# A change to a kernel

A Trainium2 kernel in raw Bass. Each change is traced through the code before it is run; then its result is given, and at the end why.

## The inputs

From the reference program:

~~~python
kernel_name = 'mk_xattn_ffn_d2_seqx_r8_48dc53'
~~~

The reference program's inputs, by name, type and shape:

~~~text
x: float32 [32, 100, 256]
ctx_2048: float32 [32, 1444, 256]
mask_BxSxS2_ff0: float32 [32, 100, 1444]
L0_xattn_Wq: float32 [256, 256]
L0_xattn_bq: float32 [256]
L0_xattn_Wk: float32 [256, 256]
L0_xattn_bk: float32 [256]
L0_xattn_Wv: float32 [256, 256]
L0_xattn_bv: float32 [256]
L0_xattn_Wo: float32 [256, 256]
L0_xattn_bo: float32 [256]
L0_ffn_lut: float32 [16]
L0_ffn_gate_idx: int32 [688, 256]
L0_ffn_up_idx: int32 [688, 256]
L0_ffn_down_idx: int32 [256, 688]
L1_xattn_wq: float32 [256, 256]
L1_xattn_bq: float32 [256]
L1_xattn_wk: float32 [256, 256]
L1_xattn_bk: float32 [256]
L1_xattn_wv: float32 [256, 256]
L1_xattn_bv: float32 [256]
L1_xattn_wo: float32 [256, 256]
L1_xattn_bo: float32 [256]
L1_ffn_Wr: float32 [256, 12]
L1_ffn_br: float32 [12]
L1_ffn_w1: float32 [12, 256, 640]
L1_ffn_b1: float32 [12, 640]
L1_ffn_w2: float32 [12, 640, 256]
L1_ffn_b2: float32 [12, 256]
L1_ffn_Wp1: float32 [256, 128]
L1_ffn_bp1: float32 [128]
L1_ffn_Wp2: float32 [128, 1]
L1_ffn_bp2: float32 [1]
~~~

## The kernel

This version passes the check below. Parts that the changes do not touch are left out, as marked.

~~~python
from contextlib import ExitStack
import numpy as np
import concourse.bass as bass
from concourse import mybir
F32 = mybir.dt.float32
BF16 = mybir.dt.bfloat16
I32 = mybir.dt.int32
ALU = mybir.AluOpType
ACT = mybir.ActivationFunctionType
AX = mybir.AxisListType
B, S, D = 32, 100, 256
T = 1444
KT = -(-T // 128)
TP = KT * 128
LAST = T - (KT - 1) * 128
H, HD = 16, 16
NP = H // 2
INTER, IT = 688, 6
LUT = 16
E, HID, HT = 12, 640, 5
TOPK = 3
EPS_LN, EPS_Q = 1e-5, 1e-8
MAGIC = 1.5 * 2.0 ** 23
G = NP * KT // 2
TERMS = [(k, *p) for k in range(2) for p in ((0, 0), (0, 1), (1, 0))]
SPLITS = {22 + 6 * (i // 2) + 2 * (i % 2): i for i in range(6)}
LAG = 3
VW = 2 * HD + 1
MC = 482
NB1 = B - 1
LAST_IT = B - 2
FIRST = 3
CHUNK = {g: i for i, g in enumerate((0, 3, 5, 8, 10, 13, 16, 19, 22, 25, 28, 31))}
HALF_END = 41
K_IN = 19
M_MAIN = 16
SIDE_UNITS = (28, 36)
def pieces(l, side):
    at = {g: [] for g in range(G)}
    if side:
        for u in range(24):
            at[K_IN + u * (HALF_END - K_IN) // 24].append(u)
        for u in range(24, SIDE_UNITS[l]):
            at[HALF_END + (u - 24) * (G - HALF_END) // max(SIDE_UNITS[l] - 24, 1)].append(u)
    else:
        n = 48 - SIDE_UNITS[l]
        for i in range(n):
            at[i * M_MAIN // n].append(SIDE_UNITS[l] + i)
    return at
FOLD_1, TURN_1 = M_MAIN, 17
FOLD_0, TURN_0 = HALF_END, 43
MASK_AT = (6, 17, 37)
FFN_AT = (19, 22, 25)
UNITS = [[pieces(l, side) for side in range(2)] for l in range(2)]
def wait(eng, sem, value):
    if isinstance(value, int) and value <= 0:
        return
    eng.wait_ge(sem, value)
def exists(b):
    return not isinstance(b, int) or 0 <= b < B
def before(layer, b):
    if not isinstance(b, int):
        return (1, b - 2) if layer == 0 else (0, b + 1)
    if layer == 0:
        return (1, b - 2) if b >= 2 else ((0, b - 1) if b == 1 else None)
    return (0, b + 1) if b < NB1 else (1, b - 1)
def count_before(layer, b, per, k):
    p = before(layer, b)
    return (0, 0) if p is None else (p[0], p[1] * per + k + 1)
class Link:
    def __init__(self, eng, sem, per, b, k=0):
        self.eng, self.sem, self.per, self.b, self.k, self.first = eng, sem, per, b, k, k
    def ready(self):
        if self.k > self.first:
            self.eng.wait_ge(self.sem, self.b * self.per + self.k)
    def __call__(self, step):
        self.ready()
        step().then_inc(self.sem, 1)
        self.k += 1
    def end(self):
        assert self.k == self.per, (self.k, self.per)
def build(nc, a, out):
    with ExitStack() as ctx:
        def sem(name):
            return ctx.enter_context(nc.semaphore(name))
        def sems(name):
            return [sem(f"{name}_l{i}") for i in range(2)]
        program(nc, a, out, ctx, sem, sems)
def program(nc, a, out, ctx, sem, sems):
    def sb(stack, name, shape, dt):
        return stack.enter_context(nc.sbuf_tensor(name, shape, dt))
    x2_dram = nc.dram_tensor("x2_dram", (B, S, D), F32, kind="Internal").ap()
    x3_dram = nc.dram_tensor("x3_dram", (B, S, D), F32, kind="Internal").ap()
# ... lines 94 to 96 left out
    bank = [ctx.enter_context(nc.psum_tensor(f"bank{i}", [128, 512], F32)) for i in range(8)]
    p1 = ExitStack()
    ctx_t = sb(p1, "ctx_t", [128, 2, TP], F32)
    c_parts = sb(p1, "c_parts", [128, 2, 2, TP], BF16)
    k_parts = sb(p1, "k_parts", [128, 2, 2, TP], BF16)
    khat = [sb(p1, f"khat{i}", [128, NP, TP], BF16) for i in range(2)]
# ... lines 103 to 113 left out
    mask_abs = sb(p1, "mask_abs", [S, 3], F32)
    mask_any = sb(p1, "mask_any", [1, 1], F32)
    mask_flag = sb(p1, "mask_flag", [1, 1], I32)
    ones_col = sb(p1, "ones_col", [128, 1], F32)
# ... lines 118 to 146 left out
    x3 = sb(p1, "x3", [S, D], F32)
    rec = sb(p1, "rec", [S, NP, 2], F32)
    o_n = sb(p1, "o_n", [S, D], F32)
    y = sb(p1, "y", [S, D], F32)
    t1 = sb(p1, "t1", [S, D], F32)
    q_nat = sb(p1, "q_nat", [S, D], F32)
    q_int = sb(p1, "q_int", [S, D], BF16)
    amax = sb(p1, "amax", [S, 1], F32)
    s_q = sb(p1, "s_q", [S, 1], F32)
    rs_q = sb(p1, "rs_q", [S, 1], F32)
    yT = sb(p1, "yT", [128, 2, S], F32)
    qT = sb(p1, "qT", [128, 2, S], BF16)
    ex = sb(p1, "ex", [128, 2, S], F32)
    ex1 = sb(p1, "ex1", [128, 2, S], F32)
    hg = sb(p1, "hg", [128, 2, S], F32)
    hbuf = sb(p1, "hbuf", [128, IT, S], F32)
    w_nat, w_t = (k_parts[:, i, :, 0:1024].bitcast(F32).rearrange("p m (k c) -> p m k c", k=2) for i in range(2))
    w_int = k_parts[:, 0, :, 1024:1536].rearrange("p m (k c) -> p m k c", k=2)
    w_amax = sb(p1, "w_amax", [128, 4], F32)
    w_s = sb(p1, "w_s", [128, 4], F32)
    w_rs = sb(p1, "w_rs", [128, 4], F32)
    w_sb = sb(p1, "w_sb", [128, 4, S], F32)
    p1.close()
    p2 = ctx.enter_context(ExitStack())
    X = sb(p2, "X", [S, B, D], F32)
    Y = sb(p2, "Y", [S, B, D], F32)
    acc = sb(p2, "acc", [S, B, D], F32)
    YT = sb(p2, "YT", [128, 2, B * S], F32)
    w1 = [sb(p2, f"w1_{i}", [128, 2, HID], F32) for i in range(2)]
    w2 = [sb(p2, f"w2_{i}", [128, HT, D], F32) for i in range(2)]
    b1 = [sb(p2, f"b1_{i}", [128, HT], F32) for i in range(2)]
    g_e = [sb(p2, f"g_e{i}", [S, B], F32) for i in range(2)]
    hid = [sb(p2, f"hid{i}", [128, HT, 4 * S], F32) for i in range(2)]
    wr = sb(p2, "wr", [128, 2, E], F32)
# ... lines 181 to 198 left out
    top = sb(p2, "top", [S, TOPK, B], F32)
# ... lines 200 to 223 left out
    chk_in, chk_abs, flag_mm, flag_ready = (sem(n) for n in ("chk_in", "chk_abs", "flag_mm", "flag_ready"))
    k_hi, k_mm, kv_lo = sems("kv_hi"), sems("kv_mm"), sems("kv_lo")
    khat_ready = sems("khat_ready")
# ... lines 227 to 230 left out
    m_split = [sems(f"max_split{h}") for h in range(2)]
# ... lines 232 to 242 left out
    cp = {k: sem(f"cp_{k}") for k in steps}
    dv = {k: sem(f"dv_{k}") for k in ("y1", "h0", "h1", "h2", "x1", "x2", "q1i", "q1n", "q1lo", "o1i", "x3", "y0", "q0n", "q0lo")}
# ... lines 245 to 257 left out
    sc_bank, mx_bank, o_bank, kv_bank, ch = bank[0:2], bank[2:4], bank[4:6], bank[6], bank[7]
    chb = ch[:, :].bitcast(BF16)
    def rows(ap, n):
        return ap.partition_broadcast(n)
    def group(g):
        return g // (KT // 2), 2 * (g % (KT // 2))
# ... lines 264 to 270 left out
    def _(sp):
        def hold(sem, value):
            wait(sp, sem, value)
            if not isinstance(value, int):
                sp.sem_inc(tick, 1)
        n = [0]
        def w(dst, src):
            n[0] += 1
            sp.dma_start(dst, src).then_inc(attn_weights, 16)
# ... lines 280 to 297 left out
        assert n[0] == N_DMA
        def load_ctx(l, b):
            pl, v = count_before(l, b, 6, 5)
            hold(c_lo[pl], v)
            src = a["ctxT"][b].rearrange("(k p) t -> p k t", p=128)
            sp.dma_start(ctx_t[:, :, 0:T], src).then_inc(ctx_ready[l], 16)
            sp.dma_start(ctx_t[:, :, T:TP], src[:, :, 0:TP - T]).then_inc(ctx_ready[l], 16)
        def load_qhat(l, b):
            hold(dv["q0lo" if l == 0 else "q1lo"], b + 1)
            hold(sc_done[l], b * G)
            if isinstance(b, int) and b == 0:
                sp.wait_ge(const_ready, N_CONST)
            for s in range(2):
                for r, part in enumerate((0, 0, 1)):
                    p = 64 * s + HD * r
                    sp.dma_start(qhat[l][p:p + HD, :, s, :], q_parts[l][:, s, part, :]).then_inc(qhat_ready[l], 16)
                p = 64 * s + 3 * HD
                sp.dma_start(qhat[l][p:p + 3, :, s, :], zeros3[:, :, :]).then_inc(qhat_ready[l], 16)
        def load_khat(l, b):
            for s in range(2):
                hold(kv_lo[l], b * 12 + 3 * s + 3)
                if s == 0:
                    hold(sc_done[l], b * G)
                    if isinstance(b, int) and b == 0:
                        sp.wait_ge(const_ready, N_CONST)
                        sp.wait_ge(lut_done, 1)
                for r, part in enumerate((0, 1, 0)):
                    p = 64 * s + HD * r
                    sp.dma_start(khat[l][p:p + HD, :, :], k_parts[:, s, part, :]).then_inc(khat_ready[l], 16)
        def load_max(l, b, h):
            hold(m_split[h][l], b + 1)
            hold(m_mm[l], b * 48 + 24 * (h + 1))
            for s in range(2):
                p = 64 * s + 3 * HD
                sp.dma_start(qhat[l][p:p + 3, 4 * h:4 * h + 4, s, :],
                             m_parts[h][12 * s:12 * s + 12, :]).then_inc(m_rows[h][l], 16)
        def slot_a(b):
            side, post, prep = b - 1, b - 2, b + 1
            if exists(side):
                load_qhat(1, side)
            if exists(prep):
# ... lines 339 to 354 left out
            if exists(b):
                load_max(0, b, 1)
            if exists(side):
                load_max(1, side, 0)
        def slot_b(b):
            main, side = b - 1, b + 1
            if exists(side):
                load_qhat(0, side)
            if exists(b + 2):
                hold(dv["y0"], b + 2)
                sp.dma_start(x_q[:, :], a["x"][b + 2]).then_inc(x_q_in, 16)
            if exists(b):
                load_ctx(1, b)
                hold(chk_abs, 3 * b)
                sp.dma_start(mask_chk[:, :], a["mask"][b]).then_inc(chk_in, 16)
            if exists(b - 1):
                hold(dv["x3"], b - 1)
                hold(x2_out, 16 * b)
                sp.dma_start(x2_in[:, :], x2_dram[b - 1]).then_inc(x2_in_s, 16)
            if exists(side):
                load_khat(0, side)
            if exists(main):
                load_max(1, main, 1)
            if exists(b):
                hold(dv["x2"], b + 1)
                sp.dma_start(x2_dram[b], x2[:, :]).then_inc(x2_out, 16)
            if exists(side):
                load_max(0, side, 0)
# ... lines 383 to 402 left out
        def expert(n, p):
            sp.dma_start(w1[p][:, :, :], a["w1"][n].rearrange("(k p) o -> p k o", p=128)).then_inc(w_in[p], 16)
            sp.dma_start(w2[p][:, :, :], a["w2"][n].rearrange("(k p) o -> p k o", p=128)).then_inc(w_in[p], 16)
            sp.dma_start(b1[p][:, :], a["b1"][n]).then_inc(w_in[p], 16)
# ... lines 407 to 417 left out
    def _(te):
# ... lines 419 to 429 left out
                                 w_sb[:, 2 * m + k, :], ident[:, :], start=True, stop=True)
        last.then_inc(wq_tr, 1)
        te.wait_ge(wq_ready, 2)
        def scores(l, b, g, masked):
            j, t = group(g)
            if g >= 2:
                te.wait_ge(exp_done[l], b * G + g - 1)
            else:
                pl, v = count_before(l, b, G, G - 2 + g)
                wait(te, exp_done[pl], v)
            if g == 0:
                te.wait_ge(qhat_ready[l], 16 * 8 * (b + 1))
                te.wait_ge(khat_ready[l], 16 * 6 * (b + 1))
            if g % (G // 2) == 0:
                te.wait_ge(m_rows[g // (G // 2)][l], 16 * 2 * (b + 1))
            for n in range(2):
                o = sc_bank[g % 2][:, n * 2 * S:(n + 1) * 2 * S]
                if masked:
                    te.matmul(o, mask_sb[:, (t + n) * 128:(t + n + 1) * 128], ident2[:, :], start=True, stop=False)
                last = te.matmul(o, khat[l][:, j, (t + n) * 128:(t + n + 1) * 128],
                                 qhat[l][:, j, :, :].rearrange("p s q -> p (s q)"), start=not masked, stop=True)
            last.then_inc(sc_done[l], 1)
        def values(l, b, g):
            j, t = group(g)
            te.wait_ge(res_done[l], b * G + g + 1)
            if g % (KT // 2) == 0:
                if j >= 2:
                    te.wait_ge(o_evac[l], b * NP + j - 1)
                else:
                    pl, v = count_before(l, b, NP, NP - 2 + j)
                    wait(te, o_evac[pl], v)
            pb = probs[:, g % 4, :].bitcast(BF16)
            for s in range(2):
# ... lines 463 to 472 left out
        def chunk(l, b, i, half):
            if half:
                pass
            elif i == 0:
                te.wait_ge(c_lo[l], 6 * (b + 1))
                pl, v = count_before(l, b, 12, 11)
                wait(te, kv_lo[pl], v)
            else:
                te.wait_ge(kv_lo[l], b * 12 + i)
            if i < 6:
                s, c = i // 3, i % 3
# ... lines 484 to 487 left out
                t = 2 * (i - 6) + half
                for n, (k, pw, pc) in enumerate(TERMS):
                    last = te.matmul(kv_bank[:, half * D:(half + 1) * D], c_parts[:, pc, k, t * 128:t * 128 + 128],
                                     wv[l][:, pw, k, :], start=(n == 0), stop=(n == 5))
            if half:
                last.then_inc(k_mm[l], 1)
        def maxima(l, b, u, masked):
            hu, c = u // 3, u % 3
            j, s = hu // 2, hu % 2
            n = min(MC, T - c * MC)
            if u == 0:
                te.wait_ge(qhat_ready[l], 16 * 8 * (b + 1))
                te.wait_ge(khat_ready[l], 16 * 6 * (b + 1))
                if masked:
                    te.wait_ge(mask_ready, 16 * (b + 1))
            if u >= 2:
                te.wait_ge(m_red[l], b * 48 + u - 1)
            else:
                pl, v = count_before(l, b, 48, 46 + u)
                wait(te, m_red[pl], v)
            o = mx_bank[u % 2][0:S, 0:n]
            if masked:
                te.matmul(o, ident[0:S, 0:S], mask_sb[:, c * MC:c * MC + n], start=True, stop=False)
            te.matmul(o, qhat[l][:, j, s, :], khat[l][:, j, c * MC:c * MC + n],
                      start=not masked, stop=True).then_inc(m_mm[l], 1)
        def max_turn(l, b, h):
            te.wait_ge(m_fold[h][l], b + 1)
            te.transpose(chb[0:24, 0:S], m_nat[h][:, :, :, :].rearrange("q s k j -> q (s k j)"),
                         identb[0:S, 0:S]).then_inc(m_tr[h][l], 1)
        def turn(src, key, to=None, idn=None):
            for k in range(2):
                last = te.transpose((to or ch)[:, k * S:(k + 1) * S], src[:, k * 128:k * 128 + 128],
                                    (idn or ident)[0:S, 0:S])
            last.then_inc(pe[key], 1)
        def product(xT, wt, key, n=2):
            for k in range(n):
                last = te.matmul(ch[0:S, 0:D], xT[:, k, :], wt[:, k, :], start=(k == 0), stop=(k == n - 1))
            last.then_inc(pe[key], 1)
        def chain_a(b, g):
            post, prep = b - 2, b + 1
            if exists(post):
# ... lines 529 to 533 left out
                if g == 14:
                    te.wait_ge(cp["o1T"], post + 1)
                    product(qT, wo1, "wo1")
            if exists(prep):
# ... lines 538 to 540 left out
                if g == 7:
                    te.wait_ge(cp["q0T"], prep + 1)
                    product(yT, wq0, "q0")
                if g == 9:
                    te.wait_ge(dv["q0n"], prep + 1)
                    turn(q_nat, "q0N")
        def chain_b(b, g):
# ... lines 548 to 552 left out
            if g == 9:
                te.wait_ge(cp["oT"], b + 1)
                product(yT, wo0, "wo")
            if g == 15:
                te.wait_ge(dv["y1"], b + 1)
                turn(y, "y1T")
            if g in FFN_AT:
                f = FFN_AT.index(g)
                if f == 0:
                    te.wait_ge(cp["y1T"], b + 1)
                    if isinstance(b, int) and b == 0:
                        te.wait_ge(lut_done, 1)
                else:
                    te.wait_ge(dv[f"h{f - 1}"], b + 1)
                if f == 0 and exists(b - 1):
                    te.wait_ge(m_split[1][1], b)
                for n in range(2):
                    for m, wt in enumerate((gate_w, up_w)):
                        for k in range(2):
                            last = te.matmul(ch[:, (2 * n + m) * S:(2 * n + m + 1) * S],
                                             wt[:, k, (2 * f + n) * 128:(2 * f + n + 1) * 128], yT[:, k, :],
                                             start=(k == 0), stop=(k == 1))
                last.then_inc(pe[f"ffn{f}"], 1)
            if g == 28:
                te.wait_ge(dv["h2"], b + 1)
                product(hbuf, down_w, "down", IT)
            if g == 36:
                te.wait_ge(dv["q1i"], b + 1)
                turn(q_int, "q1T", chb, identb)
            if g == 38:
                te.wait_ge(cp["q1T"], b + 1)
                product(qT, wq1, "q1")
            if g == 41:
                te.wait_ge(dv["q1n"], b + 1)
                turn(q_nat, "q1N")
            if g == 45:
                te.wait_ge(chk_abs, 3 * b + 3)
                te.wait_ge(dv["q1lo"], b + 1)
                if exists(b + 1):
                    te.wait_ge(m_split[0][0], b + 2)
                te.matmul(ch[0:1, 0:3], ones_col[0:S, :], mask_abs[:, :], start=True, stop=True).then_inc(flag_mm, 1)
        def slot(prev, main, side, chain, b, masked):
            (pl, pb), (ml, mb), (sl, sb_) = prev, main, side
            b_chain = chain is chain_b
            for g in range(G):
                if exists(mb):
                    scores(ml, mb, g, masked and ml == 1)
                if exists(sb_) and g - 1 in CHUNK:
                    chunk(sl, sb_, CHUNK[g - 1], 1)
                if exists(pb) and g < LAG:
                    values(pl, pb, G - LAG + g)
                if exists(mb) and g >= LAG:
                    values(ml, mb, g - LAG)
                for job, units in ((main, UNITS[ml][0]), (side, UNITS[sl][1])):
                    if exists(job[1]):
                        for u in units[g]:
                            maxima(*job, u, masked and job[0] == 1)
                if exists(mb) and g == TURN_1:
                    if b_chain and exists(b):
                        te.wait_ge(cp["y1T"], b + 1)
                    max_turn(ml, mb, 1)
                if exists(sb_):
                    if g in CHUNK:
                        chunk(sl, sb_, CHUNK[g], 0)
                    if g == TURN_0:
                        if b_chain and exists(b):
                            te.wait_ge(dv["q1lo"], b + 1)
                        max_turn(sl, sb_, 0)
                chain(b, g)
        def slots(b, masked):
            slot((1, b - 2), (0, b), (1, b - 1), chain_a, b, masked)
            slot((0, b), (1, b - 1), (0, b + 1), chain_b, b, masked)
        def iteration(b):
            if not exists(b - 1):
                slots(b, False)
                return
            te.wait_ge(flag_ready, b)
            te.sem_inc(tick, 1)
            flag = te.value_load(mask_flag[0:1, 0:1], min_val=0, max_val=1)
            with te.If(flag > 0):
                slots(b, True)
            with te.Else():
                slots(b, False)
# ... lines 636 to 642 left out
        for b in range(B):
            wait(te, e["yT"], b - 3)
            for k in range(2):
                last = te.transpose(bank[b % 4][:, k * S:(k + 1) * S], Y[:, b, k * 128:k * 128 + 128], ident[0:S, 0:S])
# ... lines 647 to 655 left out
        te.matmul(bank[5][0:S, 0:2 * E], onesS[:, :], cms[:, :, :].rearrange("p a e -> p (a e)"),
                  start=True, stop=True).then_inc(e["sums"], 1)
        te.wait_ge(e["gates"], 1)
        for b in range(B):
            if b % 4 == 0:
                wait(te, e["gT"], b // 4 - 1)
            last = te.transpose(bank[b // 4 % 2][0:E, (b % 4) * S:(b % 4 + 1) * S], gt[:, :, b], ident[0:S, 0:S])
            if b % 4 == 3:
                last.then_inc(e["gT_mm"], 1)
        for b in range(B):
            if b % 4 == 0:
                te.wait_ge(e["gT"], b // 4 + 1)
            if b % 2 == 0:
                wait(te, e["init"], b // 2 - 1)
            last = te.matmul(bank[6 + b // 2 % 2][0:S, (b % 2) * D:(b % 2 + 1) * D], gT[:, b, :], b2_s[:, :],
                             start=True, stop=True)
# ... lines 672 to 674 left out
        def hidden(n, p, tb):
            for i in range(HT):
                m = tb * HT + i
                wait(te, h_done, n * 40 + m - 3)
                for k in range(2):
                    last = te.matmul(bank[m % 4][:, 0:4 * S], w1[p][:, k, i * 128:i * 128 + 128],
                                     YT[:, k, tb * 4 * S:(tb + 1) * 4 * S], start=(k == 0), stop=(k == 1))
                last.then_inc(h_mm, 1)
        def back(n, p, tb):
            te.wait_ge(h_done, n * 40 + tb * HT + HT)
            for q in range(4):
                b = tb * 4 + q
                wait(te, y_acc, n * B + b - 3)
                for i in range(HT):
                    last = te.matmul(bank[4 + q][0:S, 0:D], hid[tb % 2][:, i, q * S:(q + 1) * S], w2[p][:, i, :],
                                     start=(i == 0), stop=(i == HT - 1))
                last.then_inc(y_mm, 1)
        def experts(i):
            for p in range(2):
                n = 2 * i + p
                te.wait_ge(w_in[p], 48 * (i + 1))
                for tb in range(8):
                    hidden(n, p, tb)
                    if tb:
                        back(n, p, tb - 1)
                back(n, p, 7)
# ... lines 701 to 714 left out
        te.wait_ge(e["small"], 1)
        te.matmul(bank[2][0:S, 0:B], wp2b[:, :], hp[:, :], start=True, stop=True).then_inc(e["z_mm"], 1)
    @block.scalar
    def _(ac):
        ac.wait_ge(wq_tr, 1)
        for m, dst in ((0, wq1), (1, wo1)):
            last = nc.scalar.activation(dst[:, :, :].rearrange("p c o -> p (c o)"), chb[:, m * 2 * D:(m + 1) * 2 * D], ACT.Copy)
        last.then_inc(wq_ready, 1)
        def exps(l, b, g):
            ac.wait_ge(sc_done[l], b * G + g + 1)
            if g >= 4:
                ac.wait_ge(pv_done[l], b * G + g - 3)
            else:
                pl, v = count_before(l, b, G, G - 4 + g)
                wait(ac, pv_done[pl], v)
            nc.scalar.activation(probs[:, g % 4, 0:4 * S], sc_bank[g % 2][:, 0:4 * S], ACT.Exp).then_inc(exp_done[l], 1)
        def evac(l, b, j):
            if j == 0:
                wait(ac, o_norm[l], b)
            ac.wait_ge(pv_done[l], b * G + (KT // 2) * (j + 1))
            nc.scalar.activation(o_raw[l][:, j, :, :].rearrange("p s c -> p (s c)"),
                                 o_bank[j % 2][0:S, 0:2 * VW], ACT.Copy).then_inc(o_evac[l], 1)
        def high(l, b, i):
            ac.wait_ge(k_mm[l], b * 12 + i + 1)
            if i < 6:
                s, c = i // 3, i % 3
                if c == 0:
                    pl, v = count_before(l, b, 96, 95)
                    wait(ac, khat_ready[pl], v)
                nc.scalar.activation(k_parts[:, s, 0, c * 512:c * 512 + 512], kv_bank[:, :], ACT.Identity,
                                     bias=bk[l][:, s:s + 1]).then_inc(k_hi[l], 1)
            else:
                t = 2 * (i - 6)
                wait(ac, pv_done[l], b * G)
                nc.scalar.activation(vhat[l][:, t:t + 2, :, 0:HD],
                                     kv_bank[:, :].rearrange("p (n h d) -> p n h d", n=2, h=H),
                                     ACT.Copy).then_inc(k_hi[l], 1)
        def c_high(l, b, i):
            c, k = i // 2, i % 2
            if i == 0:
                ac.wait_ge(ctx_ready[l], 32 * (b + 1))
            if k == 0:
                pl, v = count_before(l, b, 12, 7 + 2 * c)
                wait(ac, k_mm[pl], v)
            nc.scalar.activation(c_parts[:, 0, k, c * 512:c * 512 + 512], ctx_t[:, k, c * 512:c * 512 + 512],
                                 ACT.Copy).then_inc(c_hi[l], 1)
        def copy_T(key, b, dst, src=None):
            ac.wait_ge(pe[key], b + 1)
            nc.scalar.activation(dst[:, :, :].rearrange("p k q -> p (k q)"), (ch if src is None else src)[:, 0:2 * S],
                                 ACT.Copy).then_inc(cp[key], 1)
        def q_high(l, key, b):
            ac.wait_ge(pe[key], b + 1)
            wait(ac, qhat_ready[l], 16 * 8 * b)
            nc.scalar.activation(q_parts[l][:, :, 0, :], ch[:, 0:2 * S].rearrange("p (s q) -> p s q", s=2),
                                 ACT.Copy, scale=1.0 / HD ** 0.5).then_inc(cp[key], 1)
        def chain_a(b, g):
            post, prep = b - 2, b + 1
            if exists(post) and g == 13:
                copy_T("o1T", post, qT, chb)
            if exists(prep):
                if g == 6:
                    copy_T("q0T", prep, yT)
                if g == 10:
                    q_high(0, "q0N", prep)
        def chain_b(b, g):
            if not exists(b):
                return
            if g == 8:
                copy_T("oT", b, yT)
            if g == 16:
                copy_T("y1T", b, yT)
            if g - 1 in FFN_AT:
                f = FFN_AT.index(g - 1)
                ac.wait_ge(pe[f"ffn{f}"], b + 1)
                nc.scalar.activation(ex[:, :, :], ch[:, 0:4 * S].rearrange("p (n m q) -> p n m q", n=2, m=2)[:, :, 0, :],
                                     ACT.Exp, scale=-1.0).then_inc(cp[f"ffn{f}"], 1)
            if g == 37:
                copy_T("q1T", b, qT, chb)
            if g == 42:
                q_high(1, "q1N", b)
        def slot(prev, main, side, chain, b):
            (pl, pb), (ml, mb), (sl, sb_) = prev, main, side
            for g in range(G):
                if exists(mb):
                    exps(ml, mb, g)
                if exists(sb_) and g - 1 in CHUNK:
                    high(sl, sb_, CHUNK[g - 1])
                if exists(pb) and g == LAG:
                    evac(pl, pb, NP - 1)
                if exists(mb) and g >= 9 and (g - 9) % 6 == 0:
                    evac(ml, mb, (g - 9) // 6)
                chain(b, g)
                if exists(mb + 1) and g in SPLITS:
                    c_high(ml, mb + 1, SPLITS[g])
        def slot_a(b):
            slot((1, b - 2), (0, b), (1, b - 1), chain_a, b)
        def slot_b(b):
            slot((0, b), (1, b - 1), (0, b + 1), chain_b, b)
# ... lines 813 to 824 left out
        for b in range(B):
            ac.wait_ge(e["yT_mm"], b + 1)
            nc.scalar.activation(YT[:, :, b * S:(b + 1) * S], bank[b % 4][:, 0:2 * S].rearrange("p (k q) -> p k q", k=2),
                                 ACT.Copy).then_inc(e["yT"], 1)
        ac.wait_ge(e["exp_in"], 1)
        nc.scalar.activation(pr[:, :, :], lg[:, :, :], ACT.Exp).then_inc(e["exp"], 1)
        ac.wait_ge(e["exp_in"], 2)
        nc.scalar.activation(ex3[:, :, :], ew[:, :, :], ACT.Exp).then_inc(e["exp"], 1)
        for c in range(B // 4):
            ac.wait_ge(e["gT_mm"], c + 1)
            nc.scalar.activation(gT[:, 4 * c:4 * c + 4, :].rearrange("e b q -> e (b q)"), bank[c % 2][0:E, 0:4 * S],
                                 ACT.Copy).then_inc(e["gT"], 1)
        for c in range(B // 2):
            ac.wait_ge(e["init_mm"], c + 1)
            nc.scalar.activation(acc[:, 2 * c:2 * c + 2, :].rearrange("q b d -> q (b d)"), bank[6 + c % 2][0:S, :],
                                 ACT.Copy).then_inc(e["init"], 1)
        def experts(i):
            for p in range(2):
                n = 2 * i + p
                ac.wait_ge(w_in[p], 48 * (i + 1))
                for tb in range(8):
                    wait(ac, y_mm, n * B + (tb - 1) * 4)
                    for k in range(HT):
                        m = tb * HT + k
                        ac.wait_ge(h_mm, n * 40 + m + 1)
                        nc.scalar.activation(hid[tb % 2][:, k, :], bank[m % 4][:, 0:4 * S], ACT.Relu,
                                             bias=b1[p][:, k:k + 1]).then_inc(h_done, 1)
        experts(0)
        with ac.Fori(1, E // 2) as i:
            experts(i)
        ac.wait_ge(e["pool_mm"], 1)
        nc.scalar.activation(pooled[:, :, :].rearrange("p k b -> p (k b)"), bank[0][:, 0:2 * B], ACT.Copy,
                             scale=1.0 / S).then_inc(e["pool"], 1)
        ac.wait_ge(e["hp_mm"], 1)
        nc.scalar.activation(hp[:, :], bank[1][:, 0:B], ACT.Relu, bias=bp1[:, 0:1]).then_inc(e["hp"], 1)
        ac.wait_ge(e["z_mm"], 1)
        nc.scalar.activation(fac[:, :], bank[2][0:S, 0:B], ACT.Exp, scale=-1.0, bias=nbp2[:, 0:1]).then_inc(e["z_exp"], 1)
    @block.gpsimd
    def _(po):
# ... lines 864 to 878 left out
        po.wait_ge(w_split, 1)
        po.memset(khat[0][:, :, :], 1.0).then_inc(const_ready, 1)
        def residual(l, b, g):
            po.wait_ge(exp_done[l], b * G + g + 1)
            hi = probs[:, g % 4, :].bitcast(BF16)[:, 1:2 * 4 * S:2]
            po.tensor_tensor(rest[:, g % 4, 0:4 * S], probs[:, g % 4, 0:4 * S], hi, ALU.subtract).then_inc(res_done[l], 1)
        def power(key, b):
            po.wait_ge(ln_var[key], b + 1)
            po.tensor_tensor(rstd[:, :], veps[:, :], half_neg[0:S, 0:1], ALU.pow).then_inc(ln_rstd[key], 1)
        def chain_a(b, g):
            if exists(b + 1) and g == 3:
                power("q0", b + 1)
        def chain_b(b, g):
            if exists(b):
                if g == 13:
                    power("ffn", b)
                if g == 31:
                    power("q1", b)
        def slot(main, chain, b):
            for g in range(G):
                if exists(main[1]):
                    residual(main[0], main[1], g)
                chain(b, g)
# ... lines 902 to 917 left out
    def _(ve):
        k = [0]
        def link(ins):
            k[0] += 1
            ins.then_inc(dve_link, 1)
            ve.wait_ge(dve_link, k[0])
        ve.wait_ge(pool_pro, 4)
        for i in range(2):
            ve.tensor_copy(ident2[:, i * S:(i + 1) * S], ident[0:S, 0:S]).then_inc(const_ready, 1)
        ve.memset(ones_col[:, :], 1.0).then_inc(const_ready, 1)
        ve.wait_ge(attn_weights, 16 * N_DMA)
        for l in range(2):
# ... lines 930 to 942 left out
        link(ve.tensor_scalar(w_int.rearrange("p m k c -> p m (k c)"), wt, -127.0, None, ALU.max))
        ve.tensor_copy(w_sb[:, :, :], w_s[:, :].rearrange("p (r u) -> p r u", u=1).to_broadcast([128, 4, S])).then_inc(wq_int, 1)
        ve.wait_ge(wq_tr, 1)
        for m in range(2):
# ... lines 947 to 954 left out
        for idx, tr, dst in ((idx_g[:, :, 0:INTER], term[:, :, 0:INTER], gate_w[:, :, 0:INTER]),
# ... lines 956 to 958 left out
            for i in range(LUT):
# ... lines 960 to 962 left out
                else:
                    link(ve.tensor_scalar(tr, idx, float(i), lv, ALU.is_equal, ALU.mult))
                    link(ve.tensor_tensor(dst, dst, tr, ALU.add))
        ve.memset(khat[1][:, :, :], 1.0).then_inc(lut_done, 1)
        assert k[0] >= 1
        def reduce_unit(l, b, u):
            hu, c = u // 3, u % 3
            j, s = hu // 2, hu % 2
            h, jj = j // 4, j % 4
            ve.wait_ge(m_mm[l], b * 48 + u + 1)
            ve.tensor_reduce(mx3[:, h, s * 4 + jj, c:c + 1], mx_bank[u % 2][0:S, 0:min(MC, T - c * MC)],
                             AX.X, ALU.max).then_inc(m_red[l], 1)
        def fold(l, b, h):
            ln = Link(ve, m_link[l], 10, b, 5 * h)
# ... lines 977 to 985 left out
            ln.ready()
            ve.tensor_tensor(part[2], r1, part[1], ALU.subtract).then_inc(m_fold[h][l], 1)
        def split(l, b, h):
            ve.wait_ge(m_tr[h][l], b + 1)
            prev = before(l, b)
            if prev is not None:
                wait(ve, m_rows[h][prev[0]], 16 * 2 * (prev[1] + 1))
            ve.tensor_copy(m_parts[h][:, :], chb[0:24, 0:S]).then_inc(m_split[h][l], 1)
        def low(l, b, i):
            ve.wait_ge(k_hi[l], b * 12 + i + 1)
            if i < 6:
                s, c = i // 3, i % 3
                ve.scalar_tensor_tensor(k_parts[:, s, 1, c * 512:c * 512 + 512], kv_bank[:, :], bk[l][:, s:s + 1],
                                        k_parts[:, s, 0, c * 512:c * 512 + 512], ALU.add, ALU.subtract).then_inc(kv_lo[l], 1)
            else:
                t = 2 * (i - 6)
                ve.tensor_tensor(vhat[l][:, t:t + 2, :, HD:2 * HD], kv_bank[:, :].rearrange("p (n h d) -> p n h d", n=2, h=H),
                                 vhat[l][:, t:t + 2, :, 0:HD], ALU.subtract).then_inc(kv_lo[l], 1)
        def c_low(l, b, i):
            c, k = i // 2, i % 2
            ve.wait_ge(c_hi[l], 6 * b + i + 1)
            ve.tensor_tensor(c_parts[:, 1, k, c * 512:c * 512 + 512], ctx_t[:, k, c * 512:c * 512 + 512],
                             c_parts[:, 0, k, c * 512:c * 512 + 512], ALU.subtract).then_inc(c_lo[l], 1)
        def normalise(ln, l, b, half):
            on = o_n[:, :].rearrange("p (s j d) -> p j s d", s=2, j=NP)
            if half == 0:
                ve.wait_ge(o_evac[l], (b + 1) * NP)
                ln(lambda: ve.reciprocal(rec[:, :, :], o_raw[l][:, :, :, 2 * HD]))
                ln(lambda: ve.tensor_tensor(on, o_raw[l][:, :, :, 0:HD], o_raw[l][:, :, :, HD:2 * HD], ALU.add))
            else:
                ln(lambda: ve.tensor_tensor(on, on, rec[:, :, :].rearrange("p j (s u) -> p j s u", u=1).to_broadcast([S, NP, 2, HD]),
                                            ALU.mult))
                ln.ready()
                ve.tensor_tensor(o_n[:, :], o_n[:, :], bv_r[l][:, :], ALU.add).then_inc(o_norm[l], 1)
        def norm_stats(ln, src):
            ln(lambda: ve.bn_stats(stats[:, :], src[:, :]))
        def norm_var(ln, key):
            ln.ready()
            ve.sem_inc(tick, 1)
            ve.bn_aggr(mv[:, :], stats[:, :]).then_inc(ln.sem, 1)
            ln.k += 1
            ln.ready()
            ve.tensor_scalar(veps[:, :], mv[:, 1:2], EPS_LN, None, ALU.add).then_inc(ln_var[key], 1)
        def norm_apply(src, key, b):
            ve.wait_ge(ln_rstd[key], b + 1)
            return ve.tensor_scalar(y[:, :], src[:, :], mv[:, 0:1], rstd[:, 0:1], ALU.subtract, ALU.mult)
        def quantise(ln, src, done, part):
            if part == 0:
                ln(lambda: ve.tensor_reduce(amax[:, :], src[:, :], AX.X, ALU.max, apply_absolute_value=True))
                ln(lambda: ve.tensor_scalar(s_q[:, :], amax[:, :], 1.0 / 127.0, EPS_Q, ALU.mult, ALU.max))
            elif part == 1:
                ln(lambda: ve.reciprocal(rs_q[:, :], s_q[:, :]))
                ln(lambda: ve.tensor_scalar(t1[:, :], src[:, :], rs_q[:, 0:1], MAGIC, ALU.mult, ALU.add))
            else:
                ln(lambda: ve.tensor_scalar(t1[:, :], t1[:, :], -MAGIC, 127.0, ALU.add, ALU.min))
                ln.ready()
                ve.tensor_scalar(q_int[:, :], t1[:, :], -127.0, None, ALU.max).then_inc(done, 1)
        def q_low(l, key, b, done):
            ve.wait_ge(cp[key], b + 1)
            ve.scalar_tensor_tensor(q_parts[l][:, :, 1, :], ch[:, 0:2 * S].rearrange("p (s q) -> p s q", s=2),
                                    1.0 / HD ** 0.5, q_parts[l][:, :, 0, :], ALU.mult, ALU.subtract).then_inc(done, 1)
        state = {}
        def chain_a(b, g):
            post, prep = b - 2, b + 1
            if exists(prep):
# ... lines 1051 to 1059 left out
                if g == 8:
                    ve.wait_ge(pe["q0"], prep + 1)
                    ve.tensor_tensor(q_nat[:, :], ch[0:S, 0:D], bq_r[0][:, :], ALU.add).then_inc(dv["q0n"], 1)
                if g == 11:
                    q_low(0, "q0N", prep, dv["q0lo"])
            if exists(post):
# ... lines 1066 to 1079 left out
                if g == 17:
                    state["post"].ready()
                    state["post"].end()
                    ve.wait_ge(x2_in_s, 16 * (post + 1))
                    wait(ve, x3_out, 16 * post)
                    ve.tensor_tensor(x3[:, :], x2_in[:, :], t1[:, :], ALU.add).then_inc(dv["x3"], 1)
        def chain_b(b, g):
# ... lines 1087 to 1095 left out
                ve.wait_ge(pe["wo"], b + 1)
                ln(lambda: ve.tensor_tensor(t1[:, :], ch[0:S, 0:D], bo_r[0][:, :], ALU.add))
                ve.wait_ge(x_res_in, 16 * (b + 1))
                ln.ready()
                ve.tensor_tensor(x1[:, :], x_res[:, :], t1[:, :], ALU.add).then_inc(dv["x1"], 1)
            if g == 11:
                ve.wait_ge(dv["x1"], b + 1)
                norm_stats(ln, x1)
            if g == 12:
                norm_var(ln, "ffn")
            if g == 14:
                norm_apply(x1, "ffn", b).then_inc(dv["y1"], 1)
            if g - 1 in FFN_AT:
                ve.wait_ge(cp[f"ffn{FFN_AT.index(g - 1)}"], b + 1)
                ln(lambda: ve.tensor_scalar(ex1[:, :, :], ex[:, :, :], 1.0, None, ALU.add))
                ln(lambda: ve.reciprocal(ex1[:, 0, :], ex1[:, 0, :]))
            if g - 2 in FFN_AT:
                f = FFN_AT.index(g - 2)
                gu = ch[:, 0:4 * S].rearrange("p (n m q) -> p n m q", n=2, m=2)
                ln(lambda: ve.reciprocal(ex1[:, 1, :], ex1[:, 1, :]))
                ln(lambda: ve.tensor_tensor(hg[:, :, :], gu[:, :, 0, :], ex1[:, :, :], ALU.mult))
                ln.ready()
                ve.tensor_tensor(hbuf[:, 2 * f:2 * f + 2, :], hg[:, :, :], gu[:, :, 1, :], ALU.mult).then_inc(dv[f"h{f}"], 1)
            if g == 29:
                ve.wait_ge(pe["down"], b + 1)
                wait(ve, x2_out, 16 * b)
                ve.tensor_tensor(x2[:, :], x1[:, :], ch[0:S, 0:D], ALU.add).then_inc(dv["x2"], 1)
            if g == 30:
                ve.wait_ge(dv["x2"], b + 1)
                norm_stats(ln, x2)
                norm_var(ln, "q1")
            if g == 32:
                ln(lambda: norm_apply(x2, "q1", b))
            if g in (33, 34, 35):
                quantise(ln, y, dv["q1i"], g - 33)
            if g == 39:
                ve.wait_ge(pe["q1"], b + 1)
                ln(lambda: ve.scalar_tensor_tensor(t1[:, :], ch[0:S, 0:D], s_q[:, 0:1], sw_r[0][:, :], ALU.mult, ALU.mult))
                ln.ready()
                ve.tensor_tensor(q_nat[:, :], t1[:, :], bq_r[1][:, :], ALU.add).then_inc(dv["q1n"], 1)
            if g == 42:
                q_low(1, "q1N", b, dv["q1lo"])
            if g in MASK_AT:
                c = MASK_AT.index(g)
                ve.wait_ge(chk_in, 16 * (b + 1))
                ve.tensor_reduce(mask_abs[:, c:c + 1], mask_chk[:, c * MC:min((c + 1) * MC, T)], AX.X, ALU.max,
                                 apply_absolute_value=True).then_inc(chk_abs, 1)
            if g == 47:
                ve.wait_ge(flag_mm, b + 1)
                ln(lambda: ve.tensor_reduce(mask_any[:, :], ch[0:1, 0:3], AX.X, ALU.max))
                ln.ready()
                ve.tensor_scalar(mask_flag[:, :], mask_any[:, :], 0.0, None, ALU.is_gt).then_inc(flag_ready, 1)
                ln.end()
        L_POST0, L_POST1 = 28, 10
        def slot(main, side, chain, b):
            (ml, mb), (sl, sb_) = main, side
            for g in range(G):
                if exists(sb_) and g - 2 in CHUNK:
                    low(sl, sb_, CHUNK[g - 2])
                for job, units in ((main, UNITS[ml][0]), (side, UNITS[sl][1])):
                    if exists(job[1]):
                        for u in units[g]:
                            reduce_unit(*job, u)
                if exists(mb):
                    if g == FOLD_1:
                        fold(ml, mb, 1)
                    if g == TURN_1 + 1:
                        split(ml, mb, 1)
                if exists(sb_):
                    if g == FOLD_0:
                        fold(sl, sb_, 0)
                    if g == TURN_0 + 1:
                        split(sl, sb_, 0)
                chain(b, g)
                if exists(mb + 1) and g - 1 in SPLITS:
                    c_low(ml, mb + 1, SPLITS[g - 1])
        def slot_a(b):
            slot((0, b), (1, b - 1), chain_a, b)
        def slot_b(b):
            slot((1, b - 1), (0, b + 1), chain_b, b)
# ... lines 1176 to 1187 left out
        def over_last(ap, n):
            names = "abc"[:len(ap.shape) - 1]
            left = " ".join(names)
            return ap.rearrange(f"p {left[:-1]}({left[-1]} u) -> p {left} u", u=1).to_broadcast([*ap.shape, n])
        def over_batches(ap):
            return ap.rearrange("p (u e) -> p u e", u=1).to_broadcast([S, B, E])
# ... lines 1194 to 1204 left out
        link(ve.scalar_tensor_tensor(var[:, :], var[:, :], 1.0 / D, dif[:, :], ALU.mult, ALU.add))
        ve.tensor_scalar(var[:, :], var[:, :], EPS_LN, None, ALU.add).then_inc(e["var"], 1)
        link(ve.tensor_tensor(Y[:, :, :], X[:, :, :], over_last(mean[:, :], D), ALU.subtract))
        ve.wait_ge(e["rstd"], 1)
        ve.tensor_tensor(Y[:, :, :], Y[:, :, :], over_last(rst[:, :], D), ALU.mult).then_inc(e["y"], 1)
        link(ve.memset(onesS[:, :], 1.0))
        for i in range(E):
# ... lines 1212 to 1245 left out
        link(ve.tensor_tensor(w_e[:, 0, :], bank[5][0:S, 0:E], w_e[:, 1, :], ALU.mult))
        ve.tensor_tensor(gt[:, :, :], cm[:, 1, :, :].rearrange("p b e -> p e b"), over_last(w_e[:, 0, :], B), ALU.mult).then_inc(e["gates"], 1)
        ve.wait_ge(e["gates"], 1)
        ve.wait_ge(e["init"], B // 2)
        def experts(i):
            for p in range(2):
                n = 2 * i + p
                wait(ve, y_acc, n * B)
                ve.tensor_copy(g_e[p][:, :], gt[:, n, :]).then_inc(ge_ready, 1)
                ve.wait_ge(ge_ready, n + 1)
                for b in range(B):
                    ve.wait_ge(y_mm, n * B + b + 1)
                    ve.scalar_tensor_tensor(acc[:, b, :], bank[4 + b % 4][0:S, 0:D], g_e[p][:, b:b + 1], acc[:, b, :],
                                            ALU.mult, ALU.add).then_inc(y_acc, 1)
        experts(0)
        with ve.Fori(1, E // 2) as i:
# ... lines 1262 to 1272 left out
N_DMA = 21
N_CONST = 13
N_SMALL = 7
def kernel(**inputs):
# ... lines 1277 to 1279 left out
    def heads_last(w):
        return w.reshape(2, NP, HD, *w.shape[1:]).swapaxes(1, 2).reshape(w.shape)
# ... lines 1282 to 1299 left out
    for name, v in host.items():
        v = np.ascontiguousarray(v)
        arrays[f"in_{name}"] = v
        args[name] = nc.dram_tensor(f"in_{name}", v.shape, mybir.dt.from_np(v.dtype), kind="ExternalInput").ap()
    out = nc.dram_tensor("out_0", (B, S, D), F32, kind="ExternalOutput").ap()
# ... lines 1305 to 1308 left out
~~~

## The check

Each version is built for the chip and then run in the instruction-level simulator with its race detector on. The run must end, and the outputs must be finite and agree with the reference within bounds. A version can fail by a data race, a semaphore race, a deadlock, NaN or inf, wrong values, a read of memory that it has not written, or a refusal by the build. The simulator fills memory that was never written with NaN and refuses most reads of bytes that still belong to an earlier tile.

## Change 1, to the kernel above

~~~diff
--- before.py
+++ after.py
@@ -49,8 +49,8 @@
     return at
 FOLD_1, TURN_1 = M_MAIN, 17
 FOLD_0, TURN_0 = HALF_END, 43
-MASK_AT = (6, 17, 37)
-FFN_AT = (19, 22, 25)
+MASK_AT = (14, 28, 36)
+FFN_AT = (19, 21, 23)
 UNITS = [[pieces(l, side) for side in range(2)] for l in range(2)]
 def wait(eng, sem, value):
     if isinstance(value, int) and value <= 0:
@@ -156,7 +156,8 @@
     rs_q = sb(p1, "rs_q", [S, 1], F32)
     yT = sb(p1, "yT", [128, 2, S], F32)
     qT = sb(p1, "qT", [128, 2, S], BF16)
-    ex = sb(p1, "ex", [128, 2, S], F32)
+    ex = [sb(p1, f"ex_{i}", [128, 2, S], F32) for i in range(2)]
+    gu = [sb(p1, f"gu{i}", [128, 2, 2, S], F32) for i in range(2)]
     ex1 = sb(p1, "ex1", [128, 2, S], F32)
     hg = sb(p1, "hg", [128, 2, S], F32)
     hbuf = sb(p1, "hbuf", [128, IT, S], F32)
@@ -165,7 +166,7 @@
     w_amax = sb(p1, "w_amax", [128, 4], F32)
     w_s = sb(p1, "w_s", [128, 4], F32)
     w_rs = sb(p1, "w_rs", [128, 4], F32)
-    w_sb = sb(p1, "w_sb", [128, 4, S], F32)
+    w_sb = gu[0][:, :, :, :].rearrange("p n m q -> p (n m) q")
     p1.close()
     p2 = ctx.enter_context(ExitStack())
     X = sb(p2, "X", [S, B, D], F32)
@@ -314,16 +315,18 @@
                 p = 64 * s + 3 * HD
                 sp.dma_start(qhat[l][p:p + 3, :, s, :], zeros3[:, :, :]).then_inc(qhat_ready[l], 16)
         def load_khat(l, b):
-            for s in range(2):
-                hold(kv_lo[l], b * 12 + 3 * s + 3)
-                if s == 0:
+            for i in range(6):
+                s, c = i // 3, i % 3
+                hold(kv_lo[l], b * 12 + i + 1)
+                if i == 0:
                     hold(sc_done[l], b * G)
                     if isinstance(b, int) and b == 0:
                         sp.wait_ge(const_ready, N_CONST)
                         sp.wait_ge(lut_done, 1)
                 for r, part in enumerate((0, 1, 0)):
                     p = 64 * s + HD * r
-                    sp.dma_start(khat[l][p:p + HD, :, :], k_parts[:, s, part, :]).then_inc(khat_ready[l], 16)
+                    sp.dma_start(khat[l][p:p + HD, :, c * 512:c * 512 + 512],
+                                 k_parts[:, s, part, c * 512:c * 512 + 512]).then_inc(khat_ready[l], 16)
         def load_max(l, b, h):
             hold(m_split[h][l], b + 1)
             hold(m_mm[l], b * 48 + 24 * (h + 1))
@@ -364,9 +367,9 @@
                 hold(dv["y0"], b + 2)
                 sp.dma_start(x_q[:, :], a["x"][b + 2]).then_inc(x_q_in, 16)
             if exists(b):
-                load_ctx(1, b)
                 hold(chk_abs, 3 * b)
                 sp.dma_start(mask_chk[:, :], a["mask"][b]).then_inc(chk_in, 16)
+                load_ctx(1, b)
             if exists(b - 1):
                 hold(dv["x3"], b - 1)
                 hold(x2_out, 16 * b)
@@ -439,7 +442,7 @@
                 wait(te, exp_done[pl], v)
             if g == 0:
                 te.wait_ge(qhat_ready[l], 16 * 8 * (b + 1))
-                te.wait_ge(khat_ready[l], 16 * 6 * (b + 1))
+                te.wait_ge(khat_ready[l], 16 * 18 * (b + 1))
             if g % (G // 2) == 0:
                 te.wait_ge(m_rows[g // (G // 2)][l], 16 * 2 * (b + 1))
             for n in range(2):
@@ -497,7 +500,7 @@
             n = min(MC, T - c * MC)
             if u == 0:
                 te.wait_ge(qhat_ready[l], 16 * 8 * (b + 1))
-                te.wait_ge(khat_ready[l], 16 * 6 * (b + 1))
+                te.wait_ge(khat_ready[l], 16 * 18 * (b + 1))
                 if masked:
                     te.wait_ge(mask_ready, 16 * (b + 1))
             if u >= 2:
@@ -563,7 +566,7 @@
                     if isinstance(b, int) and b == 0:
                         te.wait_ge(lut_done, 1)
                 else:
-                    te.wait_ge(dv[f"h{f - 1}"], b + 1)
+                    te.wait_ge(cp[f"ffn{f - 1}"], b + 1)
                 if f == 0 and exists(b - 1):
                     te.wait_ge(m_split[1][1], b)
                 for n in range(2):
@@ -579,18 +582,17 @@
             if g == 36:
                 te.wait_ge(dv["q1i"], b + 1)
                 turn(q_int, "q1T", chb, identb)
-            if g == 38:
+            if g == 37:
                 te.wait_ge(cp["q1T"], b + 1)
                 product(qT, wq1, "q1")
-            if g == 41:
+            if g == 39:
                 te.wait_ge(dv["q1n"], b + 1)
                 turn(q_nat, "q1N")
-            if g == 45:
+            if g == 40:
                 te.wait_ge(chk_abs, 3 * b + 3)
-                te.wait_ge(dv["q1lo"], b + 1)
                 if exists(b + 1):
-                    te.wait_ge(m_split[0][0], b + 2)
-                te.matmul(ch[0:1, 0:3], ones_col[0:S, :], mask_abs[:, :], start=True, stop=True).then_inc(flag_mm, 1)
+                    te.wait_ge(kv_lo[0], 12 * (b + 2))
+                te.matmul(kv_bank[0:1, 0:3], ones_col[0:S, :], mask_abs[:, :], start=True, stop=True).then_inc(flag_mm, 1)
         def slot(prev, main, side, chain, b, masked):
             (pl, pb), (ml, mb), (sl, sb_) = prev, main, side
             b_chain = chain is chain_b
@@ -739,7 +741,7 @@
             if i < 6:
                 s, c = i // 3, i % 3
                 if c == 0:
-                    pl, v = count_before(l, b, 96, 95)
+                    pl, v = count_before(l, b, 16 * 18, 16 * 18 - 1)
                     wait(ac, khat_ready[pl], v)
                 nc.scalar.activation(k_parts[:, s, 0, c * 512:c * 512 + 512], kv_bank[:, :], ACT.Identity,
                                      bias=bk[l][:, s:s + 1]).then_inc(k_hi[l], 1)
@@ -786,11 +788,17 @@
             if g - 1 in FFN_AT:
                 f = FFN_AT.index(g - 1)
                 ac.wait_ge(pe[f"ffn{f}"], b + 1)
-                nc.scalar.activation(ex[:, :, :], ch[:, 0:4 * S].rearrange("p (n m q) -> p n m q", n=2, m=2)[:, :, 0, :],
-                                     ACT.Exp, scale=-1.0).then_inc(cp[f"ffn{f}"], 1)
+                if f == 2:
+                    ac.wait_ge(dv["h0"], b + 1)
+                else:
+                    wait(ac, dv["h2" if f == 0 else "h1"], b)
+                nc.scalar.activation(ex[f % 2][:, :, :], ch[:, 0:4 * S].rearrange("p (n m q) -> p n m q", n=2, m=2)[:, :, 0, :],
+                                     ACT.Exp, scale=-1.0)
+                nc.scalar.activation(gu[f % 2][:, :, :, :].rearrange("p n m q -> p (n m q)"), ch[:, 0:4 * S],
+                                     ACT.Copy).then_inc(cp[f"ffn{f}"], 1)
             if g == 37:
                 copy_T("q1T", b, qT, chb)
-            if g == 42:
+            if g == 40:
                 q_high(1, "q1N", b)
         def slot(prev, main, side, chain, b):
             (pl, pb), (ml, mb), (sl, sb_) = prev, main, side
@@ -1105,17 +1113,17 @@
                 norm_var(ln, "ffn")
             if g == 14:
                 norm_apply(x1, "ffn", b).then_inc(dv["y1"], 1)
-            if g - 1 in FFN_AT:
-                ve.wait_ge(cp[f"ffn{FFN_AT.index(g - 1)}"], b + 1)
-                ln(lambda: ve.tensor_scalar(ex1[:, :, :], ex[:, :, :], 1.0, None, ALU.add))
-                ln(lambda: ve.reciprocal(ex1[:, 0, :], ex1[:, 0, :]))
             if g - 2 in FFN_AT:
                 f = FFN_AT.index(g - 2)
-                gu = ch[:, 0:4 * S].rearrange("p (n m q) -> p n m q", n=2, m=2)
+                ve.wait_ge(cp[f"ffn{f}"], b + 1)
+                ln(lambda: ve.tensor_scalar(ex1[:, :, :], ex[f % 2][:, :, :], 1.0, None, ALU.add))
+                ln(lambda: ve.reciprocal(ex1[:, 0, :], ex1[:, 0, :]))
+            if g - 3 in FFN_AT:
+                f = FFN_AT.index(g - 3)
                 ln(lambda: ve.reciprocal(ex1[:, 1, :], ex1[:, 1, :]))
-                ln(lambda: ve.tensor_tensor(hg[:, :, :], gu[:, :, 0, :], ex1[:, :, :], ALU.mult))
+                ln(lambda: ve.tensor_tensor(hg[:, :, :], gu[f % 2][:, :, 0, :], ex1[:, :, :], ALU.mult))
                 ln.ready()
-                ve.tensor_tensor(hbuf[:, 2 * f:2 * f + 2, :], hg[:, :, :], gu[:, :, 1, :], ALU.mult).then_inc(dv[f"h{f}"], 1)
+                ve.tensor_tensor(hbuf[:, 2 * f:2 * f + 2, :], hg[:, :, :], gu[f % 2][:, :, 1, :], ALU.mult).then_inc(dv[f"h{f}"], 1)
             if g == 29:
                 ve.wait_ge(pe["down"], b + 1)
                 wait(ve, x2_out, 16 * b)
@@ -1128,21 +1136,21 @@
                 ln(lambda: norm_apply(x2, "q1", b))
             if g in (33, 34, 35):
                 quantise(ln, y, dv["q1i"], g - 33)
-            if g == 39:
+            if g == 38:
                 ve.wait_ge(pe["q1"], b + 1)
                 ln(lambda: ve.scalar_tensor_tensor(t1[:, :], ch[0:S, 0:D], s_q[:, 0:1], sw_r[0][:, :], ALU.mult, ALU.mult))
                 ln.ready()
                 ve.tensor_tensor(q_nat[:, :], t1[:, :], bq_r[1][:, :], ALU.add).then_inc(dv["q1n"], 1)
-            if g == 42:
+            if g == 41:
                 q_low(1, "q1N", b, dv["q1lo"])
             if g in MASK_AT:
                 c = MASK_AT.index(g)
                 ve.wait_ge(chk_in, 16 * (b + 1))
                 ve.tensor_reduce(mask_abs[:, c:c + 1], mask_chk[:, c * MC:min((c + 1) * MC, T)], AX.X, ALU.max,
                                  apply_absolute_value=True).then_inc(chk_abs, 1)
-            if g == 47:
+            if g == 43:
                 ve.wait_ge(flag_mm, b + 1)
-                ln(lambda: ve.tensor_reduce(mask_any[:, :], ch[0:1, 0:3], AX.X, ALU.max))
+                ln(lambda: ve.tensor_reduce(mask_any[:, :], kv_bank[0:1, 0:3], AX.X, ALU.max))
                 ln.ready()
                 ve.tensor_scalar(mask_flag[:, :], mask_any[:, :], 0.0, None, ALU.is_gt).then_inc(flag_ready, 1)
                 ln.end()
~~~

### Trace

1. The hunks in order.
- Constants: `MASK_AT` becomes (14, 28, 36), `FFN_AT` becomes (19, 21, 23).
- SBUF: `ex` becomes two buffers, `gu` (two of [128,2,2,S]) is new, `w_sb` becomes a view of `gu[0]`.
- `load_khat`: 6 column chunks of 3 DMAs replace 2 rounds of 3.
- `slot_b` on the SP queue: the mask load goes ahead of `load_ctx(1, b)`.
- `scores`, `maxima`: the `khat_ready` target becomes 16*18*(b+1).
- FFN on TensorE: f>0 waits `cp[ffn f-1]` instead of `dv[h f-1]`.
- TensorE chain_b: q1 moves to g 37, q1N to 39, the flag matmul to g 40 and into `kv_bank`, with `kv_lo[0]` replacing the q1lo and m_split waits.
- `high`: `count_before` with 288.
- ScalarE FFN: Exp plus a Copy of `ch` into `gu`; q_high at 40.
- VectorE: the FFN halves move one group later and read `gu`; q1 moves to 38, q_low to 41, the flag to 43.

2. khat counts. TP = 12*128 = 1536 = 3*512. There are 6*3 = 18 DMAs of 16, so 288 per batch. `count_before(l, b, 288, 287)` gives p*288+288, the full count for the predecessor. Both TensorE targets match: b=0 gives 288 and b=31 gives 9216. Each target is the full count, which the Trainium skill's DMA page requires before data is taken as landed.

3. Does each khat DMA read finished columns? Chunk i of `high`/`low` writes `k_parts[:, s, 0 or 1, c*512...]`, with `kv_lo` reaching b*12+i+1 afterwards. The DMA holds exactly `b * 12 + i + 1` and reads only columns c*512..+512 of that s. Later chunks write other columns. The next overwrite waits on `khat_ready` at c == 0 for both s. Nothing overlaps.

4. DMA shape: destination [16, 8, 512], strided, from source [128, 512]. `load_qhat` in the passing code has the same form, a strided `[p:p+HD, :, s, :]` from 128 partitions. Old readers of khat: `hold(sc_done[l], b * G)` stands at i == 0, ahead of all 18 on the same issuing queue.

5. Could the SP reorder lock up? The mask load holds `chk_abs >= 3*b`, met in slot_b(b-1) at g 36. `load_ctx(1,b)` holds `c_lo[0]` for b+1, produced in slot_a(b). Neither needs anything queued later, and the mask reduction at g 14 finds its input requested earlier than before.

6. `w_sb` as a view of `gu[0]`: "(n m)" gives [128,4,S], as needed. VectorE writes it before TensorE reads it in the prologue, then `wq_tr` is raised. ScalarE waits `wq_tr` before anything, so its first `gu[0]` write at chain_b(0) g 20 comes after that read.

7. FFN, batch b. TensorE f=0 at g 19; ScalarE at g 20 runs Exp (no increment), then Copy with cp. TensorE f=1 at 21 waits cp ffn0. Can f=1 overwrite `ch` while Exp reads it? Exp precedes Copy on a strict FIFO engine, and the increment sits on the later one. The prologue's wq1/wo1 pair relies on a final increment in the same way. VectorE no longer reads `ch` here, so dropping the h wait leaves no PSUM reader behind.

8. Reuse of `ex`/`gu`. Slot 0: f=0 and f=2. Slot 1: f=1. f=2 waits `dv["h0"] >= b+1`; f=0 waits `dv["h2"] >= b`; f=1 waits `dv["h1"] >= b`. For b=0 the zero value is skipped, and no older FFN use exists (the `w_sb` use of `gu[0]` is step 6's). h is raised by the last reader of `gu`, after the `ex` reader, so the slots are free when written. VectorE reads after `cp[ffn f] >= b+1`.

9. VectorE schedule: f=0 at g 21/22, f=1 at 23/24, f=2 at 25/26. No halves mix, so `ex1` and `hg` are not crossed. Each f still has four linked operations, so the count at `ln.end()` is unchanged. ScalarE at g 24 waits h0 from VectorE g 22, which needs TensorE only up to g 22. The down product at 28 waits h2. No cycle there.

10. The q1 tail. TensorE g 36 transposes; ScalarE g 37 copies after `exps(37)`, whose score was issued by TensorE earlier in g 37, so TensorE may wait `cp["q1T"]` at g 37. VectorE at 38 reads `ch`, then q1n; TensorE at 39 transposes; ScalarE at 40; VectorE q_low at 41; `max_turn` at 43 waits `dv["q1lo"]`. Each write to `ch` follows its readers.

11. Flag in `kv_bank`. For side (0, b+1), chunk 11 is issued at g 31, its half at 32, high at 32, low at 33. The matmul at 40 waits `kv_lo[0] >= 12*(b+2)`, the final count, so ScalarE and VectorE have left the bank. For b=31 there is no side; the last users were (1,30) in slot_a(31), whose low precedes the `chk_abs` reductions on VectorE, and `chk_abs >= 96` is awaited. Mask piece 2 is reduced at g 36, before 40.

12. Next writer of `kv_bank`: chunk 0 in slot_a(b+1), g 0. Its own `kv_lo` wait does not cover VectorE's read at g 43. `iteration(b+1)` begins with `te.wait_ge(flag_ready, b)` under its own b, i.e. b+1 flags, raised after that read. That closes it, through b=31 into iteration 32.

13. The removed `m_split[0][0]` wait: split at VectorE g 44 reads `chb`; who now holds back the next `ch` write? The next writers are chain_a's transposes, in lines partly left out. Their sources `y` and `q_int` are VectorE products, made in the next slot after the split in VectorE's program order; the printed transposes of such sources all wait on a `dv` semaphore. The exact waits are unseen. The q1lo wait removed is held by step 10, or with no side (b=31) by the same later VectorE products.

14. Legality and space. ScalarE Copy from PSUM to SBUF in fp32 is allowed; VectorE's `gu` operands are both SBUF starting at partition 0. Growth is 800+3200-1600 = 2400 bytes per partition; the total cannot be formed from the printed lines.

15. Weighing. No fault follows from a printed line. The riskiest new access is the flag result in `kv_bank`, closed by `te.wait_ge(flag_ready, b)` at the next iteration. What remains open is the unseen chain_a wait that must cover the split, and SBUF space. The forecast is that the version passes.

Verdict before the run: it passes the check (chance of passing: 82 in 100).

### Result

The version passed the check.

## Why change 1 passed

A near version was refused by the build:

~~~text
AssertionError: ran out of SBUF while allocating tensor w_sb (dt.float32[128, 4, 100]); need 1600B, have 400B (base=228944, top=229344)
  line 1313, in kernel: build(nc, args, out)
  line 88, in build: program(nc, a, out, ctx, sem, sems)
  line 169, in program: w_sb = sb(p1, "w_sb", [128, 4, S], F32)
  line 91, in sb: return stack.enter_context(nc.sbuf_tensor(name, shape, dt))
~~~

From that version to this one:

~~~diff
--- before.py
+++ after.py
@@ -167,5 +167,5 @@
     w_s = sb(p1, "w_s", [128, 4], F32)
     w_rs = sb(p1, "w_rs", [128, 4], F32)
-    w_sb = sb(p1, "w_sb", [128, 4, S], F32)
+    w_sb = gu[0][:, :, :, :].rearrange("p n m q -> p (n m) q")
     p1.close()
     p2 = ctx.enter_context(ExitStack())
~~~

The tightest place is SBUF space. `gu` adds 2 × 1600 = 3200 bytes per partition and the second `ex` adds 800. The near version kept `w_sb` as its own tensor. Its message says "need 1600B, have 400B (base=228944, top=229344)", and 229344 − 228944 = 400. It names `w_sb`, the last allocation before `p1.close()`.

The line `w_sb = gu[0][:, :, :, :].rearrange("p n m q -> p (n m) q")` takes no new bytes, so `p1` ends at 228944 with 400 bytes left. Net growth is 2400. The deciding rule, that tensors open together must fit below `top`, comes from the message.

The view then shares bytes with `gu[0]`. ScalarE begins with `ac.wait_ge(wq_tr, 1)`, and TensorE raises `wq_tr` on the last of the matmuls that read `w_sb`. ScalarE's first write of `gu[0]` comes later, at g 20 of `chain_b(0)`, so the shared bytes are free by then. No run shows the view without that wait (not run).

The flag matmul in `kv_bank` is held by `te.wait_ge(kv_lo[0], 12 * (b + 2))` before it. After it, `te.wait_ge(flag_ready, b)` in the next iteration holds back the next `chunk` until VectorE has read the flag.

On a chip. No chip run of this version is shown, and a pass in the simulator leaves that open.

The trace in hindsight. The forecast was right. Step 6 decided the shared bytes: the view has shape [128, 4, S], and `wq_tr` orders TensorE's read before ScalarE's write. Steps 11 and 12 closed the flag in `kv_bank`.

Step 14 counted the growth correctly, 800 + 3200 − 1600 = 2400, but left the total open. The near version's message supplies it: 400 bytes remain at `w_sb`, and the view needs none.

Step 13 rested on `chain_a` lines left out. The pass shows no race reported there in the simulator, and the unseen wait itself stays unread.

To carry over. When a change adds double buffers to a nearly full SBUF and pays for them by turning a prologue tensor into a view, add up the bytes still open together. Then find the wait that puts the prologue's last read before the new buffer's first write.
